# A change to a kernel

A Trainium2 kernel in raw Bass. Each change is traced through the code before it is run; then its result is given, and at the end why.

## The inputs

From the reference program:

~~~python
kernel_name = 'mk_gps_d1_gnn_r8_17e58e'
~~~

The reference program's inputs, by name, type and shape:

~~~text
x: float32 [1250, 512]
src: int32 [21250]
dst: int32 [21250]
edge_weight: float32 [21250]
L0_gnn_Wm: float32 [512, 256]
L0_gnn_bm: float32 [256]
L0_gnn_W1: float32 [512, 128]
L0_gnn_b1: float32 [128]
L0_gnn_gamma: float32 [128]
L0_gnn_beta: float32 [128]
L0_gnn_W2: float32 [128, 512]
L0_gnn_b2: float32 [512]
L0_mix_Wq: float32 [512, 512]
L0_mix_bq: float32 [512]
L0_mix_Wk: float32 [512, 512]
L0_mix_bk: float32 [512]
L0_mix_Wv: float32 [512, 512]
L0_mix_bv: float32 [512]
L0_mix_Wp: float32 [512, 512]
L0_mix_bp: float32 [512]
L0_ffn_Ws: float32 [512, 8]
L0_ffn_bs: float32 [8]
L0_ffn_W1: float32 [8, 512, 256]
L0_ffn_b1: float32 [8, 256]
L0_ffn_W2: float32 [8, 256, 512]
L0_ffn_b2: float32 [8, 512]
~~~

## The kernel

This version passes the check below. Parts that the changes do not touch are left out, as marked.

~~~python
from contextlib import ExitStack
import numpy as np
import concourse.bass as bass
import concourse.mybir as mybir
F32 = mybir.dt.float32
I32 = mybir.dt.int32
F16 = mybir.dt.float16
F32R = mybir.dt.float32r
ALU = mybir.AluOpType
ACT = mybir.ActivationFunctionType
X = mybir.AxisListType.X
N, D, NE = 1250, 512, 21250
TP, NT = 125, 10
KD = D // 128
H, DH = 8, 64
MD, GH = D // 2, D // 4
E, F = 8, 256
KF = F // 128
EC = NE // TP
CH = 128
NC = (N + E * (CH - 1)) // CH
RING = 8
PADID = 2000
W_ROW = D + 4
R_P, R_RS, R_NM = D, D + 1, D + 2
LN_EPS = 1e-5
WIN = 250
NW = N // WIN
AW = WIN + 1
# ... lines 30 to 45 stand in the diff
HALVES, HW = {}, 0
for _n, _w in (("ones", TP), ("before", TP), ("strip", 2 * (NG + 1)), ("upto", NG)):
    HALVES[_n] = (HW, _w)
    HW += _w
BIAS, BW = {}, 0
for _n, _w in (("q", D), ("k", D), ("p", D), ("g2", D), ("s", E), ("m", MD)):
    BIAS[_n] = (BW, _w)
    BW += _w
BIAS1, BIAS2 = BIAS["p"][0], BIAS["m"][0]
SMALL, SW = {}, 0
for _n, _w in (("gamma", 1), ("beta", 1), ("g1", 1), ("b1", KF * E), ("ws", KD * E), ("w2g", D)):
    SMALL[_n] = (SW, _w)
    SW += _w
FOLD, FW = {}, 0
for _n, _w in (("wmt", 2 * D), ("w1g", KD * GH), ("bm", 2)):
    FOLD[_n] = (FW, _w)
    FW += _w
REGION = 41184
WN = 3 * D
WP = WN + MD
LOTS = [(2 * i, min(2 * i + 2, NG)) for i in range((NG + 1) // 2)]
def build(nc, x, edge_src, edge_dst, edge_w, consts, halves, biases, small, fold, wqkv, wp, bvt, w1f, w2f, b2f, out):
    with ExitStack() as ctx:
        def sb(name, shape, dt=F32):
            return ctx.enter_context(nc.sbuf_tensor(name, shape, dt))
        def sem(name):
            return ctx.enter_context(nc.semaphore(name))
        slots = nc.dram_tensor("slots", [SLOTS, RW], F32).ap()
        x1_rows = nc.dram_tensor("x1_rows", [N, W_ROW], F32).ap()
# ... lines 75 to 78 left out
        rec_all = sb("rec", [128, NT * D])
        rec = rec_all[0:TP, :].rearrange("p (t n) -> p t n", t=NT)
        bv_col = sb("bv_col", [128, KD])
        xn = sb("xn", [TP, 2, D])
        def const(name):
            a, w = CONSTS[name]
            return cst[:, a:a + w]
        def half(name):
            a, w = HALVES[name]
            return hlf[:, a:a + w]
        def bias(name):
            a, w = BIAS[name]
            return bia[0:TP, a:a + w]
        def little(name):
# ... lines 93 to 98 stand in the diff
        w_raw = place("w_raw", 0, [128, KD, WN])
        w_hi = place("w_hi", 6144, [128, KD, WP], F32R)
        w_lo = place("w_lo", 13312, [128, KD, WP], F32R)
        q_sb = place("q_sb", 20480, [TP, NT, D])
        k_sb = place("k_sb", 25600, [TP, 2, D])
# ... lines 104 to 108 left out
        wp_raw = place("wp_raw", 32216, [128, KD, D])
        wp_hi = place("wp_hi", 34264, [128, KD, D], F32R)
        wp_lo = place("wp_lo", 36312, [128, KD, D], F32R)
        qT = place("qT", 0, [128, KD, N])
        ao = k_sb
        E0 = 34264
        hot = place("hot", E0, [TP, EC, NB], F16)
        record = place("record", E0 + 4256, [TP, EC, RW])
        src_i = place("src_i", E0 + 4936, [TP, EC], I32)
        dst_i = place("dst_i", E0 + 5112, [TP, EC], I32)
        wraw = place("wraw", E0 + 5288, [TP, EC])
        s_hi = place("s_hi", E0 + 5464, [TP, EC], I32)
        d_hi = place("d_hi", E0 + 5640, [TP, EC], I32)
        bucket = place("bucket", E0 + 5816, [TP, EC])
# ... lines 123 to 141 stand in the diff
        w2_lo = place("w2_lo", 8192, [128, KF, E * D], F32R)
        b2_sb = place("b2_sb", 16384, [128, E * D])
        row_hot = place("row_hot", 25136, [TP, NT, CH], F16)
        chunk_tag = place("chunk_tag", 25776, [TP, NT, NC], F16)
        rec_c = rec_all[:, 0:RING * W_ROW].rearrange("p (r n) -> p r n", r=RING)
        h_sb = place("h_sb", 25864, [128, 2, F])
        hT = place("hT", 26376, [128, 2, KF, CH])
        hT_hi = place("hT_hi", 26888, [128, 2, KF, CH], F32R)
        hT_lo = place("hT_lo", 27400, [128, 2, KF, CH], F32R)
# ... lines 151 to 155 left out
        xs = place("xs", 29656, [128, 2, D])
        xsT = place("xsT", 30680, [128, 2, KD, CH])
        y_sb = place("y_sb", 31704, [128, 2, D])
        o_sb = place("o_sb", 32728, [128, 2, D])
# ... lines 160 to 165 left out
        hmax = sb("hmax", [TP, 2, H])
        hsum = sb("hsum", [TP, 2, H])
        hrec = sb("hrec", [TP, 2, H])
        ctxd = sb("ctxd", [128, 4, 130])
        rden = sb("rden", [TP, 2, 2, 2])
# ... lines 171 to 179 stand in the diff
        valid = sb("valid", [TP, NT])
        oh16 = sb("oh16", [TP, NT, E], F16)
        best = sb("best", [TP, NT])
        lmax = sb("lmax", [TP, NT])
        psm = sb("psm", [TP, NT])
        cnt_i = sb("cnt_i", [TP, 2, E], I32)
        cnt = sb("cnt", [TP, 4, E])
        pos_i = sb("pos_i", [TP, NT], I32)
        ownf = sb("ownf", [1, NC])
        own_i = sb("own_i", [1, NC], I32)
        posf = sb("posf", [TP, 2, NT])
        rc_i = sb("rc_i", [TP, 2, NT], I32)
# ... lines 192 to 206 stand in the diff
            return bank[3 + w][:, 0:WIN]
        def upd_at(t):
            return bank[2 + t % 2][0:TP, :]
        def x2_at(t):
            return bank[4 + t % 2]
        def piece(a, i):
            half = E * D // 2
            return a[:, i // 2, i % 2 * half:(i % 2 + 1) * half]
        w1g = fld[:, FOLD["w1g"][0]:FOLD["w1g"][0] + KD * GH].rearrange("p (a k n) -> p a k n", a=2, k=2)
        wmt = fld[:, 0:2 * D].rearrange("p (k n) -> p k n", k=2)
        bm_col = fld[:, FOLD["bm"][0]:FOLD["bm"][0] + 2]
        ld_const, ld_half, ld_edge, ld_w, ld_bias, ld_small, ld_fold = (
            sem("ld_const"), sem("ld_half"), sem("ld_edge"), sem("ld_w"), sem("ld_bias"), sem("ld_small"),
            sem("ld_fold"))
        ld_x = [sem("ld_x0"), sem("ld_x1")]
        ld_wp, ld_w1, ld_b2, ld_bias2 = sem("ld_wp"), sem("ld_w1"), sem("ld_b2"), sem("ld_bias2")
        ld_wk = [sem(f"ld_wk{k}") for k in range(KD)]
        ld_w2k = [sem(f"ld_w2k{i}") for i in range(4)]
        ld_rec = [sem(f"ld_rec{r}") for r in range(RING)]
        ld_got = sem("ld_got")
        slot_zero, slot_st, x1_st = sem("slot_zero"), sem("slot_st"), sem("x1_st")
        out_st = [sem("out_st0"), sem("out_st1")]
        zeros_set, top_col, top_row, top_val, top_bc, top_sb, w_exp = (
            sem("zeros_set"), sem("top_col"), sem("top_row"), sem("top_val"), sem("top_bc"), sem("top_sb"), sem("w_exp"))
        hot_ok, count_ps, count_ok, total_ps, first_ok, own_ok, own_ps, at_ok = (
            sem("hot_ok"), sem("count_ps"), sem("count_ok"), sem("total_ps"), sem("first_ok"), sem("own_ok"),
            sem("own_ps"), sem("at_ok"))
        pre_ps, pick_ok, lot_ok = sem("pre_ps"), sem("pick_ok"), sem("lot_ok")
        fold_ps, fold_hi, fold_ok, foldb_ok = sem("fold_ps"), sem("fold_hi"), sem("fold_ok"), sem("foldb_ok")
        w_hi_ok, w_lo_ok, xT_lo_ok, wp_hi_ok, wp_lo_ok, aoT_lo_ok = (
            sem("w_hi_ok"), sem("w_lo_ok"), sem("xT_lo_ok"), sem("wp_hi_ok"), sem("wp_lo_ok"), sem("aoT_lo_ok"))
        stat_ok, var_ok, std_ok, xn_ok, xT_ps, xT_ok = (
            sem("stat_ok"), sem("var_ok"), sem("std_ok"), sem("xn_ok"), sem("xT_ps"), sem("xT_ok"))
        q_ps, k_ps, v_ps, m_ps = sem("q_ps"), sem("k_ps"), sem("v_ps"), sem("m_ps")
        q_got, k_got, v_ok, m_ok = sem("q_got"), sem("k_got"), sem("v_ok"), sem("m_ok")
        shifted, exp_ok, soft_ok, qT_ps, qT_ok, ctx_ps, ctx_ok, ctx_ok1, ctxd_zero = (
            sem("shifted"), sem("exp_ok"), sem("soft_ok"), sem("qT_ps"), sem("qT_ok"), sem("ctx_ps"), sem("ctx_ok"),
            sem("ctx_ok1"), sem("ctxd_zero"))
# ... lines 245 to 252 stand in the diff
            sem("hid_ps"), sem("hidc_ok"), sem("hn_ps"), sem("hvar_ok"), sem("hstd_ok"), sem("hn_ok"), sem("hT_ps"),
            sem("hidT_ok"), sem("upd_ps"), sem("upd_ok"), sem("relu_ok"), sem("x1_ok"))
        var2_ok, std2_ok, x2_ok, x2T_ps, x2T_ok, log_ps, log_ok, lexp_ok, oh_ok, rank_ps = (
            sem("var2_ok"), sem("std2_ok"), sem("x2_ok"), sem("x2T_ps"), sem("x2T_ok"), sem("log_ps"),
            sem("log_ok"), sem("lexp_ok"), sem("oh_ok"), sem("rank_ps"))
        fac_ok, fac_st, tab_ok, ctab_ps, id_ok, exp_of = (
            sem("fac_ok"), sem("fac_st"), sem("tab_ok"), sem("ctab_ps"), sem("id_ok"), sem("exp_of"))
        w2_hi_ok, w2_lo_ok, w2_lo_ok0, hT_hi_ok, hT_lo_ok = (
            sem("w2_hi_ok"), sem("w2_lo_ok"), sem("w2_lo_ok0"), sem("hT_hi_ok"), sem("hT_lo_ok"))
        xs_ok, xsT_ps, xsT_ok, h_ps, h_ok, hc_ps, gelu_ok, y_ps, y_ok, o_ok = (
            sem("xs_ok"), sem("xsT_ps"), sem("xsT_ok"), sem("h_ps"), sem("h_ok"), sem("hc_ps"), sem("gelu_ok"),
            sem("y_ps"), sem("y_ok"), sem("o_ok"))
        v_step = sem("v_step")
# ... lines 266 to 276 left out
        block = ctx.enter_context(nc.Block())
        @block.sync
        def _(sp):
            def edges(v):
                return v.rearrange("(p c) -> p c", p=TP)
            split(sp, lambda a, b: src_i[a:b], lambda a, b: edges(edge_src)[a:b], ld_edge)
            split(sp, lambda a, b: dst_i[a:b], lambda a, b: edges(edge_dst)[a:b], ld_edge)
            split(sp, lambda a, b: wraw[a:b], lambda a, b: edges(edge_w)[a:b], ld_w)
# ... lines 285 to 292 stand in the diff
                split(sp, lambda a, b: rec[a:b, t0:t0 + 5, :], lambda a, b: xv[a:b, t0:t0 + 5, :], ld_x[h])
            sp.dma_start(fld[:, :], fold).then_inc(ld_fold, 16)
            for k in range(KD):
                sp.dma_start(w_raw[:, k, :], wqkv[:, k, :]).then_inc(ld_wk[k], 16)
            sp.dma_start(bia[:, 0:BIAS1], biases[0:BIAS1].partition_broadcast(128)).then_inc(ld_bias, 16)
            sp.dma_start(wp_raw[:, :, :], wp).then_inc(ld_wp, 16)
            sp.dma_start(bv_col[:, :], bvt).then_inc(ld_wp, 16)
            sp.dma_start(bia[:, BIAS1:BIAS2], biases[BIAS1:BIAS2].partition_broadcast(128)).then_inc(ld_bias2, 16)
            sp.dma_start(sml[:, :], small).then_inc(ld_small, 16)
            sp.wait_ge(mix_ps, NT)
            sp.wait_ge(slot_st, 16 * EC)
            sp.dma_start(got[:, :, :], slots.rearrange("(p c) k -> p c k", p=128)).then_inc(ld_got, 16)
            sp.dma_start(w1_sb[0][:, :, :], w1f[:, 0:KD // 2, :]).then_inc(ld_w1, 16)
            sp.wait_ge(hid_ps, NW)
            for i in range(4):
                sp.dma_start(piece(w2_raw, i), piece(w2f, i)).then_inc(ld_w2k[i], 16)
            sp.dma_start(w1_sb[1][:, :, :], w1f[:, KD // 2:KD, :]).then_inc(ld_w1, 16)
            sp.dma_start(b2_sb[:, :], b2f.partition_broadcast(128)).then_inc(ld_b2, 16)
            for t in range(NT):
                sp.wait_ge(x1_ok, t + 1)
                split(sp, lambda a, b: x1_rows[t * TP + a:t * TP + b, 0:D], lambda a, b: rec[a:b, t, :], x1_st)
            sp.wait_ge(fac_ok, 1)
            sp.dma_start(x1_rows.rearrange("(t p) n -> p t n", p=TP)[:, :, D:W_ROW],
                         factors[:, :, :]).then_inc(fac_st, 16)
        @block.gpsimd
        def _(pool):
            pool.memset(zeros[:, :], 0.0).then_inc(zeros_set, 1)
            pool.wait_ge(slot_zero, 16)
            pool.wait_ge(w_exp, 1)
            for g in range(NG):
                if g == 0 or lot_of[g] != lot_of[g - 1]:
                    pool.wait_ge(lot_ok, lot_of[g] + 1)
# ... lines 325 to 343 stand in the diff
                pool.tensor_tensor(rec[:, t, :], rec[:, t, :], upd[:, t % 2, :], ALU.add).then_inc(x1_ok, 1)
            pool.wait_ge(w2_hi_ok, 1)
            pool.tensor_tensor(piece(w2_lo, 0), piece(w2_raw, 0), piece(w2_hi, 0), ALU.subtract).then_inc(w2_lo_ok0, 1)
            pool.wait_ge(x1_st, 32 * NT)
            pool.wait_ge(fac_st, 16)
            pool.wait_ge(id_ok, 1)
            def gather(c):
                if c >= RING:
                    pool.wait_ge(o_ok, c - RING + 1)
                pool.indirect_dma_start(rec_c[:, c % RING, :], None, x1_rows,
                                        bass.IndirectOffsetOnAxis(ap=get_i[:, c:c + 1], axis=0)
# ... lines 355 to 357 left out
            for c in range(NC):
                pool.wait_ge(o_ok, c + 1)
                pool.indirect_dma_start(out, bass.IndirectOffsetOnAxis(ap=out_i[:, c:c + 1], axis=0),
                                        o_sb[:, c % 2, :], None, bounds_check=N - 1,
# ... lines 362 to 367 left out
        def _(pe):
# ... lines 369 to 371 left out
            pe.transpose(bank[3][0:1, 0:TP], top[:, 0:1], ident[0:TP, 0:TP]).then_inc(top_row, 1)
# ... lines 373 to 380 left out
            pe.matmul(bank[4][0:TP, 0:1], ones[0:1, 0:TP], top[0:1, 2:3], start=True, stop=True).then_inc(top_bc, 1)
# ... lines 382 to 384 left out
            def prefix(g):
# ... lines 386 to 389 left out
                pe.matmul(p3, half("before")[0:TP, :], hg, start=True, stop=False, skip_group_check=True)
                for s in range(1, GC):
                    pe.matmul(p3[:, s:GC, :], half("ones")[0:TP, :], hg[:, 0:GC - s, :], start=False, stop=False,
                              skip_group_check=True)
                if g == 0:
                    pe.wait_ge(first_ok, 1)
                pe.matmul(p3, half("upto")[0:NG + 1, g:g + 1].to_broadcast([NG + 1, TP]),
                          counts[:, :].unsqueeze(1).to_broadcast([NG + 1, GC, NB]), start=False, stop=True,
                          skip_group_check=True).then_inc(pre_ps, 1)
# ... lines 399 to 401 left out
            for m in range(KD):
                for k in range(2):
                    mm = pe.matmul(bank[(5, 7)[m // 2]][:, m % 2 * MD:(m % 2 + 1) * MD].rearrange("p (a n) -> p a n", a=2),
                                   wmt[:, k, m * 128:(m + 1) * 128], w1g[:, :, k, :],
                                   start=(k == 0 and m % 2 == 0), stop=(k == 1), skip_group_check=True)
            mm.then_inc(fold_ps, 1)
            pe.wait_ge(top_sb, 1)
            for k in range(2):
                mm = pe.matmul(bank[4][0:TP, 0:MD].rearrange("p (a n) -> p a n", a=2),
                               bm_col[:, k:k + 1].to_broadcast([128, TP]), w1g[:, :, k, :],
# ... lines 412 to 420 stand in the diff
                    pe.wait_ge(xT_lo_ok, t)
                    if t >= 3:
                        pe.wait_ge(qT_ok, t - 2)
                for k in range(KD):
                    mm = pe.transpose(bank[0][:, k * TP:(k + 1) * TP], xn[:, t % 2, k * 128:(k + 1) * 128],
                                      ident[0:TP, 0:TP])
# ... lines 427 to 433 left out
            def project(t):
                pe.wait_ge(xT_ok, t + 1)
                pe.wait_ge(xT_lo_ok, t + 1)
                if t == 0:
                    pe.wait_ge(w_hi_ok, KD)
                    pe.wait_ge(w_lo_ok, KD)
                    pe.wait_ge(at_ok, 1)
# ... lines 441 to 455 left out
            def context(t):
# ... lines 457 to 466 left out
                for k in range(KD):
                    kk = k_sb[:, r, k * 128:(k + 1) * 128]
                    first, last = t == 0 and k == 0, t == NT - 1
                    mm = pe.matmul(ctx_at(k), kk, v_sb[:, r, k, :], start=first or (t == 0 and k == 3), stop=last,
                                   skip_group_check=True)
# ... lines 472 to 497 left out
            def ao_turn(t):
                pe.wait_ge(ao_ok, t + 1)
                if t == 1:
                    pe.wait_ge(row_ok, 1)
# ... lines 502 to 507 left out
            def mix_out(t):
                pe.wait_ge(aoT_ok, t + 1)
                if t >= 2:
                    pe.wait_ge(mix_ok, t - 1)
# ... lines 512 to 524 left out
            for t in range(NT):
                if t + 2 < NT:
                    attend(t + 2)
                if t + 1 < NT:
                    ao_turn(t + 1)
# ... lines 530 to 544 stand in the diff
                if n >= 3:
                    m = n - 3
                    pe.wait_ge(turn_a if m % 2 == 0 else turn_v, m // 2 + 1)
                for j in range(lo, hi):
                    mm = pe.transpose(turn_at(n)[0:TP, (j - lo) * TP:(j - lo + 1) * TP],
                                      adjw[:, t, j // 2, j % 2 * TP:(j % 2 + 1) * TP], ident[0:TP, 0:TP])
                mm.then_inc(turn_ps, 1)
            def inward(t):
                for w in range(NW):
# ... lines 554 to 560 stand in the diff
                    adj_turn(t, part_)
                inward(t)
            ws = little("ws").rearrange("p (k e) -> p k e", k=KD)
            def outward(w, half_):
                for j in range(5 * half_, 5 * half_ + 5):
                    mm = pe.matmul(hid_at(w), msg[:, j, 0:GH], adjT[:, j, w * WIN:(w + 1) * WIN], start=False,
                                   stop=(j == NT - 1), skip_group_check=True)
                if half_ == 1:
                    mm.then_inc(hid_ps, 1)
            def hid_turn(w):
# ... lines 571 to 573 left out
                for i in range(2):
                    mm = pe.transpose(bank[0][0:TP, i * GH:(i + 1) * GH], hidc[:, w % 2, i * TP:(i + 1) * TP], ident)
                mm.then_inc(hn_ps, 1)
            def hid_back(w):
# ... lines 578 to 580 left out
                for i in range(2):
                    mm = pe.transpose(bank[1][:, i * TP:(i + 1) * TP], hid[:, w % 2, i, :], ident[0:TP, 0:TP])
# ... lines 583 to 597 left out
            def route(t):
                pe.wait_ge(x2T_ok, t + 1)
                pe.wait_ge(hidT_ok, min(t // 2 + 3, NW))
# ... lines 601 to 686 left out
        def _(dve):
            steps = [0]
            def own_step(ins):
                ins.then_inc(v_step, 1)
                steps[0] += 1
                dve.wait_ge(v_step, steps[0])
# ... lines 693 to 697 left out
            dve.scalar_tensor_tensor(bucket[:, :], s_hi[:, :], float(NW), d_hi[:, :], ALU.mult, ALU.add)
            dve.scalar_tensor_tensor(record[:, :, 0], s_hi[:, :], -float(TP), src_i[:, :], ALU.mult, ALU.add)
            dve.scalar_tensor_tensor(record[:, :, 1], d_hi[:, :], -float(WIN), dst_i[:, :], ALU.mult, ALU.add)
            dve.wait_ge(ld_w, 32)
            own_step(dve.tensor_reduce(top[:, 0:1], wraw[:, :], X, ALU.max))
# ... lines 703 to 705 left out
            for i in range(4):
                a, b = 4 * GC * i, (4 * GC * (i + 1) if i < 3 else EC)
                dve.tensor_tensor(hot[:, a:b, :], const("buck")[0:TP, :].unsqueeze(1).to_broadcast([TP, b - a, NB]),
                                  bucket[:, a:b].unsqueeze(2).to_broadcast([TP, b - a, NB]),
                                  ALU.is_equal).then_inc(hot_ok, 1)
                if i == 0:
                    dve.wait_ge(top_row, 1)
                    own_step(dve.tensor_reduce(top[0:1, 1:2], bank[3][0:1, 0:TP], X, ALU.max))
                    dve.tensor_scalar(top[0:1, 2:3], top[0:1, 1:2], 0.0, -1.0, ALU.max, ALU.mult).then_inc(top_val, 1)
            dve.wait_ge(count_ps, 1)
            with nc.allow_low_precision(reason="whole numbers up to GC * TP, exact in float16"):
                dve.tensor_reduce(counts[:, :], bank[2][0:NG + 1, 0:GC * NB].rearrange("p (c b) -> p b c", c=GC), X,
                                  ALU.add).then_inc(count_ok, 1)
            dve.memset(prs[:, 2, :], 0.0)
# ... lines 720 to 732 stand in the diff
                                           hot[:, g * GC:(g + 1) * GC, :], ALU.mult))
                with nc.allow_low_precision(reason="whole numbers below SLOTS, one of them not zero"):
                    dve.tensor_reduce(slot_i[:, g * GC:(g + 1) * GC], picked[:, :, :], X, ALU.add).then_inc(pick_ok, 1)
                dve.wait_ge(pick_ok, g + 1)
            def finish_lot(i):
                g0, g1 = LOTS[i]
                a, b = g0 * GC, g1 * GC
                own_step(dve.tensor_scalar(s_hi[:, a:b], slot_i[:, a:b], CH.bit_length() - 1, None,
                                           ALU.logical_shift_right))
# ... lines 742 to 753 stand in the diff
                    dve.wait_ge(ld_x[t // 5], 32)
                dve.bn_stats(stat[:, t, :], rec[:, t, 0:D]).then_inc(stat_ok, 1)
            def norm_var(t):
                dve.wait_ge(stat_ok, t + 1)
                dve.bn_aggr(mv[:, t, :], stat[:, t, :]).then_inc(var_ok, 1)
            for t in range(NT + 1):
                if t < NT:
                    norm_stats(t)
                if t >= 1:
                    norm_var(t - 1)
# ... lines 764 to 771 stand in the diff
            for i in range(2):
                dve.wait_ge(fold_hi, i + 1)
                dve.tensor_tensor(w_lo[:, 2 * i:2 * i + 2, WN:WP], bank[(5, 7)[i]][:, :].rearrange("p (k n) -> p k n", k=2),
                                  w_hi[:, 2 * i:2 * i + 2, WN:WP], ALU.subtract).then_inc(fold_ok, 1)
            dve.wait_ge(std_ok, 1)
            own_step(dve.reciprocal(rstd[:, :], std[:, :]))
            def norm(t):
                if t >= 2:
                    dve.wait_ge(xT_ps, t - 1)
                dve.tensor_scalar(xn[:, t % 2, :], rec[:, t, 0:D], mv[:, t, 0:1], rstd[:, t:t + 1],
                                  ALU.subtract, ALU.mult).then_inc(xn_ok, 1)
            def xT_split(t):
                dve.wait_ge(xT_ok, t + 1)
                dve.tensor_tensor(xT_lo[:, t % 2, :, :], bank[0][:, 0:KD * TP].rearrange("p (k n) -> p k n", k=KD),
                                  xT_hi[:, t % 2, :, :], ALU.subtract).then_inc(xT_lo_ok, 1)
# ... lines 787 to 793 left out
            for t in range(NT):
# ... lines 795 to 798 left out
                def shift(i, b, a, ps, got_):
                    dve.wait_ge(ps, t + 1)
                    dve.tensor_tensor(a, bank[3 + i][0:TP, :], bias(b), ALU.add).then_inc(got_, 1)
                    dve.wait_ge(got_, t + 1)
                    own_step(dve.tensor_reduce(hmax[:, i, :], heads[i], X, ALU.max))
                    dve.tensor_tensor(heads[i], heads[i], hmax[:, i, :].unsqueeze(2).to_broadcast([TP, H, DH]),
                                      ALU.subtract).then_inc(shifted, 1)
# ... lines 806 to 819 left out
                dve.tensor_tensor(msg[:, t, :], bank[6][0:TP, 0:MD], bias("m"), ALU.add).then_inc(m_ok, 1)
# ... lines 821 to 827 left out
            for k in range(KD):
                dve.tensor_tensor(wp_lo[:, k, :], wp_raw[:, k, :], wp_hi[:, k, :], ALU.subtract).then_inc(wp_lo_ok, 1)
            dve.wait_ge(ctx_ps, NT)
            ctx_copies(dve.tensor_copy, 0).then_inc(ctx_ok, 1)
            def aoT_split(t):
                dve.wait_ge(aoT_ok, t + 1)
                dve.tensor_tensor(xT_lo[:, t % 2, :, :], bank[5 + t % 2][:, 0:KD * TP].rearrange("p (k n) -> p k n", k=KD),
                                  xT_hi[:, t % 2, :, :], ALU.subtract).then_inc(aoT_lo_ok, 1)
            def attend(t):
# ... lines 837 to 849 left out
                dve.tensor_tensor(ao[:, t % 2, :], ao[:, t % 2, :], q_sb[:, t, :], ALU.add).then_inc(ao_ok, 1)
            def mix_add(t):
                dve.wait_ge(mix_ps, t + 1)
                dve.tensor_tensor(rec[:, t, :], rec[:, t, :], bank[t % 2][0:TP, :], ALU.add).then_inc(mix_ok, 1)
            for t in range(NT):
                attend(t)
                if t == 0:
                    dve.wait_ge(row_ps, 1)
                    dve.wait_ge(ld_bias2, 16)
                    dve.tensor_tensor(bias("p"), bias("p"), bank[6][0:TP, :], ALU.add).then_inc(row_ok, 1)
# ... lines 860 to 866 left out
            dve.memset(adj[:, :], 0.0).then_inc(adj_zero, 1)
            mix_add(NT - 2)
            mix_add(NT - 1)
            dve.memset(d_hot[:, :, WIN:AW], 1.0)
            for t in range(NT):
                dve.wait_ge(mix_ok, t + 1)
                dve.tensor_tensor(rec[:, t, :], rec[:, t, :], bias("p"), ALU.add).then_inc(bp_ok, 1)
# ... lines 874 to 884 stand in the diff
            own_step(dve.reciprocal(rinv[:, :], rse[:, :]))
            dve.engine_nop().then_inc(rinv_ok, 1)
            def turn_copy(n):
                t, part_ = n // 3, n % 3
                lo, hi = (0, 4, 8)[part_], (4, 8, 10)[part_]
                dve.wait_ge(turn_ps, n + 1)
                dve.tensor_copy(adjT[:, lo:hi, t * TP:(t + 1) * TP],
                                turn_at(n)[0:TP, 0:(hi - lo) * TP].rearrange("p (j n) -> p j n", j=hi - lo)
                                ).then_inc(turn_v, 1)
            def scale_adj(t):
                a = adjw[:, t, :, 0:WIN]
                dve.tensor_scalar(a, a, rinv[:, t:t + 1], None, ALU.mult).then_inc(odd_ok, 1)
# ... lines 897 to 903 left out
            def hid_var(w):
                dve.wait_ge(hn_ps, w + 1)
                for i in range(2):
                    last = dve.bn_stats(stat[:, 2 * w + i, :], bank[0][0:TP, i * GH:(i + 1) * GH])
# ... lines 908 to 921 left out
            def upd_bias(t):
# ... lines 923 to 925 left out
                dve.tensor_tensor(upd[:, t % 2, :], upd_at(t), bias("g2"), ALU.add).then_inc(upd_ok, 1)
            def x1_norm(t):
# ... lines 928 to 933 left out
                dve.tensor_scalar(xn[:, t % 2, :], rec[:, t, :], mv[:, t, 0:1], None, ALU.subtract).then_inc(x2_ok, 1)
# ... lines 935 to 965 left out
            dve.tensor_tensor(oh16[:, :, :], prefer, over_e(best[:, :]), ALU.is_equal).then_inc(oh_ok, 1)
# ... lines 967 to 986 left out
            dve.tensor_tensor(row_hot[:, :, :], const("cols")[0:TP, 0:CH].unsqueeze(1).to_broadcast([TP, NT, CH]),
                              posf[:, 0, :].unsqueeze(2).to_broadcast([TP, NT, CH]), ALU.is_equal)
            own_step(dve.tensor_tensor(chunk_hot[:, :, :], const("cols")[0:TP, 0:NC].unsqueeze(1).to_broadcast([TP, NT, NC]),
                                       posf[:, 1, :].unsqueeze(2).to_broadcast([TP, NT, NC]), ALU.is_equal))
            dve.tensor_tensor(chunk_tag[:, :, :], chunk_hot[:, :, :],
                              const("tag")[0:TP, :].unsqueeze(2).to_broadcast([TP, NT, NC]), ALU.mult).then_inc(tab_ok, 1)
# ... lines 993 to 995 left out
            dve.tensor_scalar(own_i[:, :], ownf[:, :], float(E - 1), None, ALU.min).then_inc(exp_of, 1)
# ... lines 997 to 999 left out
            dve.tensor_scalar(get_i[:, :], idf[:, :], float(N - 1), None, ALU.min).then_inc(id_ok, 1)
# ... lines 1001 to 1005 left out
            def finish(c):
                e = dve.value_load(own_i[0:1, c:c + 1], min_val=0, max_val=E - 1)
                dve.wait_ge(y_ps, c + 1)
                dve.tensor_tensor(y_sb[:, c % 2, :], bank[3 + c % 2][:, :], b2_sb[:, bass.ds(e * D, D)],
                                  ALU.add).then_inc(y_ok, 1)
# ... lines 1011 to 1013 left out
                dve.scalar_tensor_tensor(o_sb[:, c % 2, :], y_sb[:, c % 2, :],
                                         rec_c[:, c % RING, R_P:R_P + 1], rec_c[:, c % RING, 0:D], ALU.mult, ALU.add).then_inc(o_ok, 1)
            def hT_split(c):
                dve.wait_ge(hT_hi_ok, c + 1)
                dve.tensor_tensor(hT_lo[:, c % 2, :, :], hT[:, c % 2, :, :], hT_hi[:, c % 2, :, :],
                                  ALU.subtract).then_inc(hT_lo_ok, 1)
            for i in range(1, 4):
                dve.wait_ge(w2_hi_ok, i + 1)
                dve.tensor_tensor(piece(w2_lo, i), piece(w2_raw, i), piece(w2_hi, i),
                                  ALU.subtract).then_inc(w2_lo_ok, 1)
# ... lines 1024 to 1033 left out
        def _(act):
# ... lines 1035 to 1037 left out
            for k in range(KD):
                act.wait_ge(ld_wk[k], 16)
                act.activation(w_hi[:, k, 0:WN], w_raw[:, k, :], ACT.Copy).then_inc(w_hi_ok, 1)
            act.wait_ge(fold_ps, 1)
            for i in range(2):
                act.activation(w_hi[:, 2 * i:2 * i + 2, WN:WP], bank[(5, 7)[i]][:, :].rearrange("p (k n) -> p k n", k=2),
                               ACT.Copy).then_inc(fold_hi, 1)
            act.wait_ge(var_ok, NT)
            act.activation(std[:, :], mv[:, :, 1], ACT.Sqrt, bias=const("eps")[0:TP, :]).then_inc(std_ok, 1)
            def x_copy(t):
# ... lines 1048 to 1050 left out
                act.activation(xT_hi[:, t % 2, :, :],
                               bank[0][:, 0:KD * TP].rearrange("p (k n) -> p k n", k=KD), ACT.Copy).then_inc(xT_ok, 1)
            def q_copy(t):
# ... lines 1054 to 1056 left out
                act.activation(qT[:, :, t * TP:(t + 1) * TP],
                               bank[0][:, 0:KD * TP].rearrange("p (k n) -> p k n", k=KD), ACT.Copy).then_inc(qT_ok, 1)
            x_copy(0)
            for t in range(NT):
# ... lines 1061 to 1068 left out
                if t == NT - 2:
                    act.wait_ge(ld_wp, 32)
                    act.wait_ge(pick_ok, NG)
                    act.activation(wp_hi[:, :, :], wp_raw[:, :, :], ACT.Copy).then_inc(wp_hi_ok, 1)
# ... lines 1073 to 1075 left out
                act.activation(v_sb[:, t % 2, :, 0:128], bank[5][0:TP, :].rearrange("p (k n) -> p k n", k=KD),
                               ACT.Copy).then_inc(v_ok, 1)
# ... lines 1078 to 1082 left out
            ctx_copies(lambda dst, src: act.activation(dst, src, ACT.Copy), 1).then_inc(ctx_ok1, 1)
            act.wait_ge(m_ps, NT)
            for t in range(NT):
                act.wait_ge(aoT_ps, t + 1)
                if t >= 2:
                    act.wait_ge(mix_ps, t - 1)
# ... lines 1089 to 1100 stand in the diff
            def turn_copy(n):
                t, part_ = n // 3, n % 3
                lo, hi = (0, 4, 8)[part_], (4, 8, 10)[part_]
                act.wait_ge(turn_ps, n + 1)
                act.activation(adjT[:, lo:hi, t * TP:(t + 1) * TP],
                               turn_at(n)[0:TP, 0:(hi - lo) * TP].rearrange("p (j n) -> p j n", j=hi - lo),
                               ACT.Copy).then_inc(turn_a, 1)
# ... lines 1108 to 1116 left out
            def hid_copy(w):
# ... lines 1118 to 1120 left out
                act.activation(hidc[:, w % 2, :], hid_at(w), ACT.Identity, bias=little("g1")).then_inc(hidc_ok, 1)
            def hid_std(w):
                act.wait_ge(hvar_ok, w + 1)
                act.activation(std[:, 2 * w:2 * w + 2], mv[:, 2 * w:2 * w + 2, 1], ACT.Sqrt,
                               bias=const("eps")[0:TP, :]).then_inc(hstd_ok, 1)
# ... lines 1126 to 1131 left out
            def relu(t):
                act.wait_ge(upd_ok, t + 1)
                act.activation(upd[:, t % 2, :], upd[:, t % 2, :], ACT.Relu, scale=valid[:, t:t + 1]).then_inc(relu_ok, 1)
            def x2_copy(t):
# ... lines 1136 to 1138 left out
                act.activation(x2T[:, t % 2, :, :],
                               x2_at(t)[:, 0:KD * TP].rearrange("p (k n) -> p k n", k=KD), ACT.Copy).then_inc(x2T_ok, 1)
            def w2_high(i):
                act.wait_ge(ld_w2k[i], 16)
                act.activation(piece(w2_hi, i), piece(w2_raw, i), ACT.Copy).then_inc(w2_hi_ok, 1)
# ... lines 1144 to 1156 left out
            act.activation(std[:, :], mv[:, :, 1], ACT.Sqrt, bias=const("eps")[0:TP, :]).then_inc(std2_ok, 1)
# ... lines 1158 to 1166 left out
            def xs_copy(c):
# ... lines 1168 to 1170 left out
                act.activation(xsT[:, c % 2, :, :], bank[7 * (c % 2)][:, :].rearrange("p (k n) -> p k n", k=KD),
                               ACT.Copy).then_inc(xsT_ok, 1)
            def gelu(c):
# ... lines 1174 to 1177 left out
                for f in range(KF):
                    b1 = little("b1").rearrange("p (f e) -> p f e", f=KF)
                    act.activation(hT[:, c % 2, f, :], bank[2][:, f * CH:(f + 1) * CH], ACT.Gelu,
                                   bias=b1[:, f, bass.ds(e, 1)]).then_inc(gelu_ok, 1)
                act.wait_ge(gelu_ok, 2 * c + 2)
                act.activation(hT_hi[:, c % 2, :, :], hT[:, c % 2, :, :], ACT.Copy).then_inc(hT_hi_ok, 1)
            for i in range(1, 4):
                w2_high(i)
            act.activation(std[:, 0:1], const("eps")[0:TP, :], ACT.Gelu)
# ... lines 1187 to 1198 left out
def constants():
    c = np.zeros((128, CW), np.float32)
    p = np.arange(128)
    def put(name, v):
        a, w = CONSTS[name]
        c[:, a:a + w] = v
    put("ident", np.eye(128))
# ... lines 1206 to 1212 stand in the diff
    put("eps", LN_EPS)
    return c
def half_constants():
    c = np.zeros((128, HW), np.float16)
    p = np.arange(128)
    def put(name, v):
        a, w = HALVES[name]
        c[:, a:a + w] = v
    put("ones", 1.0)
    put("before", p[:, None] < np.arange(TP)[None, :])
    put("strip", np.arange(2 * (NG + 1))[None, :] == NG)
    put("upto", p[:, None] <= np.arange(NG)[None, :])
    return c
def kernel(x, src, dst, edge_weight, L0_gnn_Wm, L0_gnn_bm, L0_gnn_W1, L0_gnn_b1, L0_gnn_gamma, L0_gnn_beta,
# ... lines 1227 to 1230 left out
    def arr(a):
        return np.asarray(a)
# ... lines 1233 to 1258 left out
~~~

## The check

Each version is built for the chip and then run in the instruction-level simulator with its race detector on. The run must end, and the outputs must be finite and agree with the reference within bounds. A version can fail by a data race, a semaphore race, a deadlock, NaN or inf, wrong values, a read of memory that it has not written, or a refusal by the build. The simulator fills memory that was never written with NaN and refuses most reads of bytes that still belong to an earlier tile.

## Change 1, to the kernel above

~~~diff
--- before.py
+++ after.py
@@ -30,16 +30,17 @@
 NB = NT * NW
 GC = 10
 NG = EC // GC
-PAIR = 2 * CH
-NP = (NE + NB * (PAIR - 1)) // PAIR
-NCH = 2 * NP
+NCH = (NE + NB * (CH - 1)) // CH
 SLOTS = NCH * CH
 RW = 4
 DIV = 1049
-BATCH = 32
-RB, RE = 6, 4
+BATCH = 16
+RB = 6
+WB0, WBANKS, IDLE_IN, IDLE_OUT = 2, 4, 6, 7
+TRASH = NB * AW
+HALF = 112
 CONSTS, CW = {}, 0
-for _n, _w in (("ident", 128), ("ones", 128), ("cols", WIN), ("buck", NB), ("pairs", 2),
+for _n, _w in (("ident", 128), ("ones", 128), ("cols", WIN), ("buck", NB), ("chunks", 2),
                ("tag", NT), ("prefer", NT * E), ("chunk", NC * E), ("eps", 1)):
     CONSTS[_n] = (CW, _w)
     CW += _w
@@ -93,6 +94,7 @@
             a, w = SMALL[name]
             return sml[:, a:a + w]
         ident, ones = const("ident"), const("ones")
+        ones_row, zero_col = half("ones")[0:1, :], half("before")[0:1, 0:1]
         base = (nc.sbuf_usable_end - 4 * REGION) // 32 * 32
         def place(name, col, shape, dt=F32):
             return nc.alloc_sbuf_tensor_at(name, shape, dt, offset=base + 4 * col)
@@ -123,19 +125,18 @@
         slot_i = place("slot_i", E0 + 5992, [TP, EC], I32)
         row_i = place("row_i", E0 + 6168, [TP, EC], I32)
         picked = place("picked", E0 + 6344, [TP, GC, NB])
-        zeros = place("zeros", E0 + 6848, [128, 44])
-        adj = place("adj", 0, [TP, NB * AW])
-        adjw = adj[:, :].rearrange("p (t w n) -> p t w n", t=NT, w=NW)
-        adjT = place("adjT", 12552, [TP, NT, N])
+        zeros = place("zeros", E0 + 6344, [128, 172])
+        adj = place("adj", 0, [TP, (NB + 1) * AW])
+        adjw = adj[:, 0:NB * AW].rearrange("p (t w n) -> p t w n", t=NT, w=NW)
+        adjT = place("adjT", 12808, [TP, NT, N])
         got = place("got", 32216, [128, NCH, RW])
         s_hot = place("s_hot", 33272, [128, RB, 126])
         d_hot = place("d_hot", 34032, [128, RB, 252])
-        part = place("part", 35552, [TP, RE, 252])
-        hidc = place("hidc", 25056, [128, 2, WIN])
-        hid = place("hid", 25560, [TP, 2, 2, GH])
-        hidT = place("hidT", 26072, [128, 2, WIN])
-        upd = place("upd", 26576, [TP, 2, D])
-        x2T = place("x2T", 27600, [128, 2, KD, TP])
+        hidc = place("hidc", 25312, [128, 2, WIN])
+        hid = place("hid", 25816, [TP, 2, 2, GH])
+        hidT = place("hidT", 26328, [128, 2, WIN])
+        upd = place("upd", 26832, [TP, 2, D])
+        x2T = place("x2T", 27856, [128, 2, KD, TP])
         w1_sb = [place("w1a", 36568, [128, KD // 2, E * F]), place("w1b", 20480, [128, KD // 2, E * F])]
         w2_hi = place("w2_hi", 0, [128, KF, E * D], F32R)
         w2_raw = place("w2_raw", 8192, [128, KF, E * D])
@@ -171,9 +172,11 @@
         counts = sb("counts", [NG + 1, NB], F16)
         pr_i = sb("pr_i", [TP, 2, NB], I32)
         prs = sb("prs", [TP, 3, NB])
-        own_w = sb("own_w", [TP, 2, NB])
-        own_c = sb("own_c", [TP, 2])
-        at_i = sb("at_i", [1, 2 * TP], I32)
+        some = sb("some", [TP, NB])
+        of_b = sb("of_b", [TP, 4, 2, NB])
+        of_c = sb("of_c", [TP, 5, 2])
+        bank_i = sb("bank_i", [TP, 2, 2], I32)
+        at_i = sb("at_i", [8, 128], I32)
         rs = sb("rs", [TP, NT])
         rse = sb("rse", [TP, NT])
         rinv = sb("rinv", [TP, NT])
@@ -192,15 +195,14 @@
         idf = sb("idf", [128, NC])
         out_i = sb("out_i", [128, NC], I32)
         get_i = sb("get_i", [128, NC], I32)
-        bank = [ctx.enter_context(nc.psum_tensor(f"bank{i}", [128, 512], F32)) for i in range(8)]
+        banks = ctx.enter_context(nc.psum_tensor("banks", [128, 8, 512], F32))
+        bank = [banks[:, i, :] for i in range(8)]
         def pre_at(g):
             return bank[6 if g == 1 else 1][0:TP, 0:GC * NB]
         def ctx_at(k):
             return bank[7][:, k * 129:(k + 1) * 129] if k < 3 else bank[2][:, 0:129]
         def num_at(t, half):
             return bank[((3, 2), (4, 7))[t % 2][half]][0:TP, 0:260].rearrange("p (k n) -> p k n", k=2)
-        def pair_at(i):
-            return bank[2 + i % 4][0:TP, 0:AW]
         def turn_at(n):
             return bank[n % 3]
         def hid_at(w):
@@ -245,8 +247,7 @@
         row_ps, row_ok, bp_ok = sem("row_ps"), sem("row_ok"), sem("bp_ok")
         num_ps, num_used, ao_ok, aoT_ps, aoT_ok, mix_ps, mix_ok = (
             sem("num_ps"), sem("num_used"), sem("ao_ok"), sem("aoT_ps"), sem("aoT_ok"), sem("mix_ps"), sem("mix_ok"))
-        adj_zero, pair_hot, pair_ps, part_ok, add_ok = (
-            sem("adj_zero"), sem("pair_hot"), sem("pair_ps"), sem("part_ok"), sem("add_ok"))
+        adj_zero, chunk_ok, chunk_ps, win_ok = sem("adj_zero"), sem("chunk_ok"), sem("chunk_ps"), sem("win_ok")
         rinv_ok, even_ok, odd_ok, turn_ps, turn_a, turn_v = (
             sem("rinv_ok"), sem("even_ok"), sem("odd_ok"), sem("turn_ps"), sem("turn_a"), sem("turn_v"))
         hid_ps, hidc_ok, hn_ps, hvar_ok, hstd_ok, hn_ok, hT_ps, hidT_ok, upd_ps, upd_ok, relu_ok, x1_ok = (
@@ -285,8 +286,8 @@
             sp.dma_start(cst[:, :], consts).then_inc(ld_const, 16)
             sp.dma_start(hlf[:, :], halves).then_inc(ld_half, 16)
             sp.wait_ge(zeros_set, 1)
-            slots_v = slots.rearrange("(p a n) k -> p a (n k)", p=128, a=24)
-            sp.dma_start(slots_v, zeros[:, :].unsqueeze(1).to_broadcast([128, 24, 44])).then_inc(slot_zero, 16)
+            slots_v = slots.rearrange("(p a n) k -> p a (n k)", p=128, a=5)
+            sp.dma_start(slots_v, zeros[:, :].unsqueeze(1).to_broadcast([128, 5, 172])).then_inc(slot_zero, 16)
             xv = x.rearrange("(t p) d -> p t d", p=TP)
             for h in range(2):
                 t0 = 5 * h
@@ -325,19 +326,6 @@
                 for c in range(g * GC, (g + 1) * GC):
                     pool.indirect_dma_start(slots, bass.IndirectOffsetOnAxis(ap=row_i[:, c:c + 1], axis=0),
                                             record[:, c, :], None).then_inc(slot_st, 16)
-            pool.wait_ge(at_ok, 1)
-            pool.wait_ge(adj_zero, 1)
-            at = [pool.alloc_register(f"at{i}") for i in range(BATCH)]
-            for i in range(NP):
-                if i % BATCH == 0:
-                    n = min(BATCH, NP - i)
-                    pool.load(at[0:n], at_i[0:1, i:i + n])
-                a = pool.snap(at[i % BATCH], min_val=0, max_val=(NB - 1) * AW)
-                pool.wait_ge(part_ok, i + 1)
-                if i >= 1:
-                    pool.wait_ge(add_ok, i)
-                pool.tensor_tensor(adj[:, bass.ds(a, AW)], adj[:, bass.ds(a, AW)], part[:, i % RE, 0:AW],
-                                   ALU.add).then_inc(add_ok, 1)
             pool.wait_ge(bp_ok, NT)
             for t in range(NT):
                 pool.wait_ge(relu_ok, t + 1)
@@ -412,9 +400,8 @@
                                start=(k == 0), stop=(k == 1))
             mm.then_inc(fold_ps, 1)
             pe.wait_ge(own_ok, 1)
-            for i in range(2):
-                mm = pe.transpose(bank[3][0:1, i * TP:(i + 1) * TP], own_c[:, i:i + 1], ident[0:TP, 0:TP])
-            mm.then_inc(own_ps, 1)
+            pe.transpose(bank[3][0:8, 0:TP], of_c[:, 0:4, :].rearrange("p a i -> p (a i)"), ident[0:TP, 0:TP]
+                         ).then_inc(own_ps, 1)
             def x_turn(t):
                 pe.wait_ge(xn_ok, t + 1)
                 if t >= 1:
@@ -530,15 +517,24 @@
                 mix_out(t)
             pe.wait_ge(num_used, NT)
             pe.wait_ge(aoT_lo_ok, NT)
-            for i in range(NP):
-                if i >= 4:
-                    pe.wait_ge(part_ok, i - 3)
-                for j in range(2):
-                    c = 2 * i + j
-                    pe.wait_ge(pair_hot, c + 1)
-                    mm = pe.matmul(pair_at(i), s_hot[:, c % RB, 0:TP], d_hot[:, c % RB, 0:AW],
-                                   start=(j == 0), stop=(j == 1))
-                mm.then_inc(pair_ps, 1)
+            pe.wait_ge(row_ok, 1)
+            at = [pe.alloc_register(f"pe_at{i}") for i in range(2 * BATCH)]
+            for c in range(NCH):
+                i = c % BATCH
+                if i == 0:
+                    h, o = c // HALF, c % HALF
+                    n = min(BATCH, NCH - c)
+                    pe.load(at[0:n], at_i[h:h + 1, o:o + n])
+                    pe.load(at[BATCH:BATCH + n], at_i[2 + h:3 + h, o:o + n])
+                b_in = pe.snap(at[i], min_val=WB0, max_val=WB0 + WBANKS - 1)
+                b_new = pe.snap(at[BATCH + i], min_val=WB0, max_val=IDLE_IN)
+                if c >= WBANKS:
+                    pe.wait_ge(win_ok, c - WBANKS + 1)
+                pe.matmul(banks[0:TP, bass.ds(b_new, 1), AW + 1:AW + 2], ones_row, zero_col, start=True, stop=False,
+                          skip_group_check=True)
+                pe.wait_ge(chunk_ok, c + 1)
+                pe.matmul(banks[0:TP, bass.ds(b_in, 1), 0:AW], s_hot[:, c % RB, 0:TP], d_hot[:, c % RB, 0:AW],
+                          start=False, stop=True, skip_group_check=True).then_inc(chunk_ps, 1)
             def adj_turn(t, part_):
                 n = 3 * t + part_
                 lo, hi = (0, 4, 8)[part_], (4, 8, 10)[part_]
@@ -554,7 +550,7 @@
                     pe.matmul(hid_at(w), msg[:, t, GH:MD], adjw[:, t, w, 0:WIN], start=(t == 0),
                               stop=False, skip_group_check=True)
             pe.wait_ge(mix_ok, NT)
-            pe.wait_ge(part_ok, NP)
+            pe.wait_ge(win_ok, NCH)
             for t in range(NT):
                 pe.wait_ge(even_ok if t % 2 == 0 else odd_ok, t // 2 + 1)
                 for part_ in range(3):
@@ -720,13 +716,13 @@
             dve.wait_ge(top_bc, 1)
             dve.tensor_copy(top[:, 3:4], bank[4][0:TP, 0:1]).then_inc(top_sb, 1)
             dve.wait_ge(total_ps, 1)
-            own_step(dve.tensor_scalar(pr_i[:, 0, :], bank[3][0:TP, 256:256 + NB], float(PAIR - 1), None, ALU.add))
-            own_step(dve.tensor_scalar(pr_i[:, 1, :], pr_i[:, 0, :], PAIR.bit_length() - 1, None,
+            own_step(dve.tensor_scalar(pr_i[:, 0, :], bank[3][0:TP, 256:256 + NB], float(CH - 1), None, ALU.add))
+            own_step(dve.tensor_scalar(pr_i[:, 1, :], pr_i[:, 0, :], CH.bit_length() - 1, None,
                                        ALU.logical_shift_right))
             own_step(dve.tensor_copy(prs[:, 0, :], pr_i[:, 1, :]))
             own_step(dve.tensor_tensor_scan(prs[:, 1, :], prs[:, 0, :], prs[:, 2, :], 0.0, ALU.add, ALU.add))
             own_step(dve.tensor_tensor(prs[0:1, 2, :], prs[0:1, 1, :], prs[0:1, 0, :], ALU.subtract))
-            dve.tensor_scalar(counts[0:1, :], prs[0:1, 2, :], float(PAIR), None, ALU.mult).then_inc(first_ok, 1)
+            dve.tensor_scalar(counts[0:1, :], prs[0:1, 2, :], float(CH), None, ALU.mult).then_inc(first_ok, 1)
             def pick(g):
                 dve.wait_ge(pre_ps, g + 1)
                 own_step(dve.tensor_tensor(picked[:, :, :], pre_at(g).rearrange("p (c b) -> p c b", c=GC),
@@ -742,12 +738,32 @@
                 own_step(dve.tensor_scalar(bucket[:, a:b], s_hi[:, a:b], -float(SLOTS - 1), None, ALU.mult))
                 dve.scalar_tensor_tensor(row_i[:, a:b], slot_i[:, a:b], float(NCH), bucket[:, a:b], ALU.mult,
                                          ALU.add).then_inc(lot_ok, 1)
+            dve.wait_ge(slot_zero, 16)
             pick(0)
             pick(1)
             finish_lot(0)
-            own_step(dve.tensor_tensor(own_w[:, :, :], prs[:, 1:2, :].to_broadcast([TP, 2, NB]),
-                                       const("pairs")[0:TP, :].unsqueeze(2).to_broadcast([TP, 2, NB]), ALU.is_le))
-            own_step(dve.tensor_reduce(own_c[:, :], own_w[:, :, :], X, ALU.add))
+            ends = prs[:, 1:2, :].to_broadcast([TP, 2, NB])
+            chunks = const("chunks")[0:TP, :].unsqueeze(2).to_broadcast([TP, 2, NB])
+            dve.tensor_scalar(some[:, :], prs[:, 0, :], 0.0, None, ALU.is_gt)
+            dve.tensor_tensor(of_b[:, 0, :, :], ends, chunks, ALU.is_le)
+            dve.tensor_tensor(of_b[:, 2, :, :], ends, chunks, ALU.is_equal)
+            own_step(dve.scalar_tensor_tensor(of_b[:, 3, :, :], ends, -1.0, chunks, ALU.add, ALU.is_equal))
+            own_step(dve.tensor_tensor(of_b[:, 1, :, :], of_b[:, 0, :, :],
+                                       some[:, :].unsqueeze(1).to_broadcast([TP, 2, NB]), ALU.mult))
+            own_step(dve.tensor_reduce(of_c[:, 0:4, :], of_b[:, :, :, :], X, ALU.add))
+            dve.tensor_copy(bank_i[:, 0, :], of_c[:, 1, :])
+            dve.tensor_scalar(of_c[:, 4, :], of_c[:, 0, :], float(NB - 1), float(AW), ALU.min, ALU.mult)
+            own_step(dve.tensor_scalar(of_c[:, 2:4, :], of_c[:, 2:4, :], 1.0, None, ALU.min))
+            dve.tensor_copy(of_c[0:1, 2, 0:1], ones[0:1, 0:1])
+            own_step(dve.tensor_scalar(bank_i[:, 1, :], bank_i[:, 0, :], WBANKS - 1, None, ALU.bitwise_and))
+            own_step(dve.tensor_scalar(of_c[:, 0, :], bank_i[:, 1, :], float(WB0), None, ALU.add))
+            dve.scalar_tensor_tensor(of_b[:, 0, 0, 0:2], of_c[:, 0, :], -float(IDLE_IN), of_c[:, 2, :], ALU.add, ALU.mult)
+            dve.scalar_tensor_tensor(of_b[:, 0, 0, 2:4], of_c[:, 0, :], -float(IDLE_OUT), of_c[:, 3, :], ALU.add, ALU.mult)
+            own_step(dve.scalar_tensor_tensor(of_b[:, 0, 0, 4:6], of_c[:, 4, :], -float(TRASH), of_c[:, 3, :], ALU.add,
+                                              ALU.mult))
+            dve.tensor_scalar(of_c[:, 1, :], of_b[:, 0, 0, 0:2], float(IDLE_IN), None, ALU.add)
+            dve.tensor_scalar(of_c[:, 2, :], of_b[:, 0, 0, 2:4], float(IDLE_OUT), None, ALU.add)
+            own_step(dve.tensor_scalar(of_c[:, 3, :], of_b[:, 0, 0, 4:6], float(TRASH), None, ALU.add))
             dve.engine_nop().then_inc(own_ok, 1)
             def norm_stats(t):
                 if t % 5 == 0:
@@ -764,8 +780,7 @@
             dve.wait_ge(fold_ps, 2)
             dve.tensor_copy(bias("m"), bank[4][0:TP, 0:MD]).then_inc(foldb_ok, 1)
             dve.wait_ge(own_ps, 1)
-            dve.tensor_scalar(at_i[:, :], bank[3][0:1, 0:2 * TP], float(NB - 1), float(AW), ALU.min, ALU.mult
-                              ).then_inc(at_ok, 1)
+            dve.tensor_copy(at_i[:, 0:TP], bank[3][0:8, 0:TP]).then_inc(at_ok, 1)
             for k in range(KD):
                 dve.wait_ge(w_hi_ok, k + 1)
                 dve.tensor_tensor(w_lo[:, k, 0:WN], w_raw[:, k, :], w_hi[:, k, 0:WN], ALU.subtract).then_inc(w_lo_ok, 1)
@@ -874,11 +889,11 @@
             dve.wait_ge(ld_got, 16)
             for c in range(NCH):
                 if c >= RB:
-                    dve.wait_ge(pair_ps, (c - RB) // 2 + 1)
+                    dve.wait_ge(chunk_ps, c - RB + 1)
                 dve.tensor_scalar(d_hot[:, c % RB, 0:WIN], const("cols"), got[:, c, 1:2], None, ALU.is_equal)
                 dve.tensor_scalar(s_hot[:, c % RB, 0:TP], const("cols")[:, 0:TP], got[:, c, 0:1], got[:, c, 2:3],
-                                  ALU.is_equal, ALU.mult).then_inc(pair_hot, 1)
-            dve.wait_ge(add_ok, NP)
+                                  ALU.is_equal, ALU.mult).then_inc(chunk_ok, 1)
+            dve.wait_ge(win_ok, NCH)
             own_step(dve.tensor_reduce(rs[:, :], adjw[:, :, :, WIN], X, ALU.add))
             dve.tensor_scalar(valid[:, :], rs[:, :], 0.0, None, ALU.is_gt)
             own_step(dve.tensor_scalar(rse[:, :], rs[:, :], 1e-6, None, ALU.add))
@@ -1089,12 +1104,22 @@
                 act.activation(xT_hi[:, t % 2, :, :],
                                bank[5 + t % 2][:, 0:KD * TP].rearrange("p (k n) -> p k n", k=KD),
                                ACT.Copy).then_inc(aoT_ok, 1)
-            act.wait_ge(ld_got, 16)
-            for i in range(NP):
-                act.wait_ge(pair_ps, i + 1)
-                if i >= RE:
-                    act.wait_ge(add_ok, i - RE + 1)
-                act.activation(part[:, i % RE, 0:AW], pair_at(i), ACT.Copy).then_inc(part_ok, 1)
+            act.wait_ge(at_ok, 1)
+            act.wait_ge(adj_zero, 1)
+            act.wait_ge(mix_ok, NT)
+            at = [act.alloc_register(f"act_at{i}") for i in range(2 * BATCH)]
+            for c in range(NCH):
+                i = c % BATCH
+                if i == 0:
+                    h, o = c // HALF, c % HALF
+                    n = min(BATCH, NCH - c)
+                    act.load(at[0:n], at_i[4 + h:5 + h, o:o + n])
+                    act.load(at[BATCH:BATCH + n], at_i[6 + h:7 + h, o:o + n])
+                b_out = act.snap(at[i], min_val=WB0, max_val=IDLE_OUT)
+                w = act.snap(at[BATCH + i], min_val=0, max_val=TRASH)
+                act.wait_ge(chunk_ps, c + 1)
+                act.activation(adj[:, bass.ds(w, AW)].unsqueeze(1), banks[0:TP, bass.ds(b_out, 1), 0:AW], ACT.Copy
+                               ).then_inc(win_ok, 1)
             def scale_adj(t):
                 a = adjw[:, t, :, 0:WIN]
                 act.activation(a, a, ACT.Copy, scale=rinv[:, t:t + 1]).then_inc(even_ok, 1)
@@ -1206,7 +1231,7 @@
     put("ones", 1.0)
     put("cols", np.arange(WIN)[None, :])
     put("buck", np.arange(NB)[None, :])
-    put("pairs", p[:, None] + TP * np.arange(2)[None, :])
+    put("chunks", p[:, None] + HALF * np.arange(2)[None, :])
     put("tag", PADID - (np.arange(NT)[None, :] * TP + p[:, None]))
     put("prefer", np.tile(E - np.arange(E), NT)[None, :])
     put("chunk", np.repeat(np.arange(NC), E)[None, :])
~~~

### Trace

1. The hunks, in order.
- Constants: `NCH` becomes (21250+50*127)//128 = 215, `SLOTS` 27520; `BATCH` 16, `WB0` 2, `WBANKS` 4, idle banks 6 and 7, `TRASH` 12550, `HALF` 112.
- `ones_row` and `zero_col` are f16 views of `hlf`.
- Placement: `zeros` moves onto `picked`, `adj` gains one window, `adjT` to `x2T` move by 256 words, `part` goes.
- Small tiles `some`, `of_b`, `of_c`, `bank_i`; `at_i` is [8,128].
- PSUM is one tensor `banks`.
- Semaphores `chunk_ok`, `chunk_ps`, `win_ok` replace four.
- SP clears `slots` in [128,5,172]; the Pool add loop goes.
- PE transposes eight columns, then accumulates each window in PSUM.
- DVE derives bank and window numbers, and waits on `slot_zero`.
- ACT copies windows into `adj`.

2. Slots. 128*5*172 = 110080 = 27520*4, so the clear covers everything. For slot 128c+p, `row_i` is (128c+p)*215 - 27519c = 215p+c, matching `got`; products stay under 2^24. The f16 starts are multiples of 128 up to 27520, with a factor at most 215, so exact.

3. Can `picked` overwrite `zeros` during the clear? `zeros` is E0+6344..6516, inside `picked` (to 6844). `dve.wait_ge(slot_zero, 16)` precedes `pick(0)`, and that DMA raises the semaphore by its full 16. The DMA depends only on the Pool memset, so there is no cycle. Closed.

4. Layout. `adj` ends at 51*251 = 12801, below 12808; `adjT` ends at 25308; `hidc` 25812; `hid` 26328; `hidT` 26828; `upd` 27856; `x2T` 28856. `row_hot` at 25136 now meets the tail of `adjT`, but DVE writes it after the hidden phase that consumed `hid_ps`. `got` ends at 33076 and `d_hot` at 35544. The placements between 27912 and 29656 are left out, so a neighbour of `x2T`'s new tail cannot be checked. Small tiles grow from 352 to 592 words, about 960 bytes; the whole total cannot be formed from the printed lines.

5. DVE arithmetic for chunk c. `ends <= c` counts finished buckets, empty ones included, giving bucket b. Row 1 counts only nonempty ones, giving ordinal k. Row 2 tests `ends == c` (new bucket), row 3 `ends - 1 == c` (last chunk). At c=0 no end need equal 0, but `dve.tensor_copy(of_c[0:1, 2, 0:1], ones[0:1, 0:1])` forces 1. Results: b_in = 2+(k&3); b_new = b_in or 6; b_out = b_in or 7; w = 251b or 12550. Past the last used chunk, the first spare chunk starts a fresh bank, no chunk is last, and copies go to trash. All lie within the `snap` bounds.

6. Are same-engine reads on DVE ordered? The Trainium skill's Vector engine page says a back-to-back read-after-write needs a semaphore. `some` and `of_b` rows 0, 2 are followed by the `own_step` on row 3 before row 1 or the reduce reads them. `bank_i[:, 0]` and `of_c[:, 4]` have the `min` step behind them; the forced 1 has the bitwise step behind it; `of_b[:, 0, 0, 0:4]` has the 4:6 step behind it. The queue is FIFO, so each later wait covers the earlier short ops. The bitwise op has int32 input and output. Closed.

7. Transpose and loads. `of_c[:, 0:4, :]` as (a i) puts b_in in rows 0-1, b_new in 2-3, b_out in 4-5, w in 6-7. PE loads h and 2+h, ACT 4+h and 6+h. c=0: h=0, o=0. c=112: h=1, o=0, chunk 0+112. c=208: o=96, n=7, ending at column 102. All are below the 125 written. 112 is a multiple of 16, so no batch straddles rows. PE has `at_ok` from `project(0)`; ACT waits on it explicitly. The Trainium skill does not say whether a register load may start at partition 4; at_i is plain SBUF read by a sequencer.

8. Accumulation bits. `zero_col` is before[0,0] = (0<0) = 0. The start matmul writes column 252 across 125 partitions. The PSUM page of the Trainium skill says such a first matmul clears bits over the whole bank and the touched quadrants, here all four. Columns 0..250 are therefore overwritten by the first chunk and added to by later ones with `start=False`. For a non-new chunk only bank 6 is cleared. Values are right.

9. Can PE touch a bank ACT is reading? Window k ends at chunk c; window k+4 cannot begin before c+4, since each nonempty window has at least one chunk. PE at c+4 first waits `win_ok >= c+1`, meaning ACT finished c. Chunks c+1..c+3 use other banks. An idle ACT read uses bank 7, which PE never writes here; columns 0..250 of it were filled by the odd `num_at` turns. Middle trip c=100: PE waits `win_ok` 97, `chunk_ok` 101; DVE waited `chunk_ps` 95. Last, c=214: 211 and 215. No circular wait.

10. Entry and exit. PE holds `num_used`, `aoT_lo_ok` and `row_ok`, covering banks 2, 3, 4, 7, then 5 and 6, then row 6. ACT waits `adj_zero` and `mix_ok`. Afterwards PE and DVE wait `win_ok` 215 before reusing banks or reading `adjw`. Empty windows keep the memset zeros. The removed Pool waits protected only its own adds; `bp_ok` still guards `rec`.

11. Successive trash copies hit the same ACT bytes with no wait of their own. ACT is strict FIFO, nobody reads that window, and data is finite. Nothing turns on the order.

12. Operand shapes: PE output is [TP,1,251] against a two-dimensional moving operand of 251 elements; counts agree and stay in one bank. ACT pairs it with `unsqueeze(1)`. Register use is 32 each on PE and ACT, the same size as the old Pool batch.

13. Weighing: no definite fault appears. The riskiest access is PE reopening a rotating PSUM bank, closed by `pe.wait_ge(win_ok, c - WBANKS + 1)`. Residual doubt lies in builder acceptance of the dynamic bank operands and the unseen placements. The forecast is a pass.

Verdict before the run: it passes the check (chance of passing: 77 in 100).

### Result

The version failed with a data race.

~~~text
RaceCondition: Single-core race (core 0)
WRITE(adj_75) without proper synchronization with prior op WRITE(adj_75) which is Activation instruction #214, but this WRITE is only synchronized with Activation instructions through #213.
Prior Instruction I-10764 : ACT Activation out=[dt.float32@adj_75_set:R[Activation_tmp_10762][[12801, 125], [1, 251]]] in=[dt.float32@banks_set:R[Activation_tmp_10758][[4096, 125], [1, 251]], 0, 1, 0] func=ActivationFunctionType.Copy  update:S[win_ok]++1
Current Instruction I-10780 : ACT Activation out=[dt.float32@adj_75_set:R[Activation_tmp_10778][[12801, 125], [1, 251]]] in=[dt.float32@banks_set:R[Activation_tmp_10774][[4096, 125], [1, 251]], 0, 1, 0] func=ActivationFunctionType.Copy  update:S[win_ok]++1
~~~

## Trying a fix

Both instructions in the message are ACT copies into `adj`, each raising `win_ok`. The current write is ordered behind Activation instructions only through #213, while the prior writer is #214. A chunk that does not end its bucket gets `w` = `TRASH`, so two such chunks in a row write the same columns 12550 to 12800. `act.wait_ge(chunk_ps, c + 1)` follows PE, and PE's `win_ok` wait reaches back only to the copy of chunk c-4; nothing waits for copy c-1. Change 1's destination line in ACT's loop set this off; `part` had rotated over four slots behind `add_ok`. Step 11 saw the overlap but wrongly let queue order and the lack of readers excuse it. The repair must order each copy behind its predecessor's completion; a `win_ok` wait does so and keeps the single trash window.

~~~diff
--- before.py
+++ after.py
@@ -1119,4 +1119,6 @@
                 w = act.snap(at[BATCH + i], min_val=0, max_val=TRASH)
                 act.wait_ge(chunk_ps, c + 1)
+                if c >= 1:
+                    act.wait_ge(win_ok, c)
                 act.activation(adj[:, bass.ds(w, AW)].unsqueeze(1), banks[0:TP, bass.ds(b_out, 1), 0:AW], ACT.Copy
                                ).then_inc(win_ok, 1)
~~~

Before copy c, ACT waits until all c earlier copies have completed, so every repeated trash write is ordered. The count depends only on earlier ACT instructions, whose PE inputs never need copy c, so no circular wait appears. No memory or semaphore is added. The remaining risk is a later fault hidden by this stop, chiefly among the shifted placements whose neighbours are left out; the printed bank rotation and counts hold, so passing is likely. Chance of passing: 84 in 100.

The patched version passed the check.

The run confirms that the added `win_ok` wait removes the race and that no second fault stood behind it in the check; the patched version was not run on a chip. The patch cures the fault but adds more order than needed: only copies that write the dump window had to be ordered behind one another, yet copies into distinct bucket windows now wait for each other too. The try's "must order each copy behind its predecessor's completion" therefore asks for too much. Raising PE's wait to `win_ok` c would also order them, but would hold back the matmuls as well.

## Why change 1 failed

The rule comes from the message: two ACT writes of the same SBUF bytes need a wait or an explicit drain between them even on ACT's own queue. Before the change the adds into `adj` were the Pool's, and `pool.wait_ge(add_ok, i)` kept each behind the one before it. By the printed code a chip's result would not suffer: `adjw` stops at `NB * AW`, so no printed line reads the dump window. The patch orders these writes for the check and changes no value that a printed line uses.

The trace in hindsight. Step 11 stood on the fault and closed it: "ACT is strict FIFO, nobody reads that window, and data is finite. Nothing turns on the order." It assumed that unread bytes cannot fail. The check lists a data race as a failure in itself, and FIFO issue is not completion, as the trace's step 6 had respected on DVE. Setting `TRASH` as the target of several successive chunks beside the waits in step 9 would have shown it: at c=1 ACT holds `chunk_ps` 2, and PE's `win_ok` wait starts only at c=4, so copy 0 is not known to be complete. Step 13's "no definite fault appears" rests on step 11 and is false with it.

Step 10 is right that the removed Pool waits protected only the Pool's own adds, but it stops there: it does not ask what orders the ACT copies that take over those writes. In step 9 bank reuse is rightly closed; it says nothing about the destination.

To carry over. When instructions write the same SBUF bytes, as idle copies to one dump area do, check that each is ordered by a semaphore (on one engine an explicit drain serves too) after the previous write of those bytes, even on one engine and even if nobody reads them, because this checker reports such a pair otherwise.
